# A change to a kernel

A Trainium2 kernel in raw Bass. Each change is traced through the code before it is run; then its result is given, and at the end why.

## The inputs

The reference program's inputs, by name, type and shape:

~~~text
x: float32 [16, 128, 128]
cond_1024: float32 [16, 128]
L0_cond_Wx: float32 [128, 512]
L0_cond_Wh: float32 [128, 512]
L0_cond_b: float32 [512]
L0_attn_W_theta: float32 [32, 128]
L0_attn_W_phi: float32 [32, 128]
L0_attn_W_g: float32 [128, 128]
L0_cond2_Wx: float32 [128, 512]
L0_cond2_Wh: float32 [128, 512]
L0_cond2_b: float32 [512]
L0_ffn_W1: float32 [128, 512]
L0_ffn_b1: float32 [512]
L0_ffn_W2: float32 [512, 128]
L0_ffn_b2: float32 [128]
~~~

## The kernel

This version passes the check below. Parts that the changes do not touch are left out, as marked.

~~~python
import math
from contextlib import ExitStack
import concourse.bass as bass
from concourse import mybir
def build(nc, x, cond, l1_wx, l1_wh, l1_b, w_theta, w_phi, w_g,
          l2_wx, l2_wh, l2_b, f_w1, f_b1, f_w2, f_b2, out):
    f32 = mybir.dt.float32
    bf16 = mybir.dt.bfloat16
    f16 = mybir.dt.float16
    ALU = mybir.AluOpType
    ACT = mybir.ActivationFunctionType
    NB, T, D = x.shape
    H = D
    LAT = w_theta.shape[0]
    P = 128
    CH = P // NB
    NCH = T // CH
    ITER = NCH // 2
    STEPS = 2 * CH
    NJ = f_w1.shape[1] // P
    WARM1 = [0, 0, 0, 0, 1, 3, 1, 3]
    WARM2 = [1, 1, 0, 1, 1, 1, 1, 1]
    GI, GF, GO, GG = range(4)
    GATES = [GF, GG, GI, GO]
# ... lines 25 to 30 stand in the diff
            return ctx.enter_context(nc.sbuf_tensor(name, shape, dt))
        def ps(name):
            return ctx.enter_context(nc.psum_tensor(name, [P, 512], f32))
        def sem(name):
            return ctx.enter_context(nc.semaphore(name))
        x_rows = sb("x_rows", [P, 2, D])
        xT = sb("xT", [P, NCH + 1, P])
        x2T = sb("x2T", [P, NCH + 1, P])
        xin = sb("xin", [P, 2, P])
        xres = sb("xres", [P, 2, P])
        ident = sb("ident", [P, P])
        ones = sb("ones", [P, P])
        wx = [sb(f"wx{n}", [P, 4 * H]) for n in (1, 2)]
        wh = [sb(f"wh{n}", [P, 4 * H]) for n in (1, 2)]
# ... lines 45 to 52 stand in the diff
        w1 = sb("w1", [P, NJ * P])
        w2 = sb("w2", [P, NJ, D])
        b1 = sb("b1", [P, NJ])
        b2 = sb("b2", [P, D])
        fgate = sb("fgate", [P, NB])
        ogate = sb("ogate", [P, NB])
        scan = sb("scan", [P, 98])
        h_hi = sb("h_hi", [P, STEPS, NB], f16)
        h_lo = sb("h_lo", [P, STEPS, NB], f16)
        warm = sb("warm", [P, 1])
        warm_w = sb("warm_w", [P, P], bf16)
        warm_x = sb("warm_x", [P, 512], bf16)
        zeros = sb("zeros", [P, 2 * P], bf16)
        ring = sb("ring", [P, STEPS, NB])
        hist = sb("hist", [P, NCH, P])
        rows = sb("rows", [P, 2, 2 * D])
        rows_t = sb("rows_t", [P, NB, 2 * D])
        rows0 = sb("rows0", [P, D])
        proj_at = sb("proj_at", [P, D])
        queries = sb("queries", [P, 2 * P])
# ... lines 73 to 78 left out
        gibank = [ps("gibank0"), ps("gibank1")]
        fobank = [ps("fobank0"), ps("fobank1")]
        cell = ps("cell")
        bankU, bankV, bankY = ps("bankU"), ps("bankV"), ps("bankY")
        c_scan, tanhc = cell[:, 0:3 * NB], cell[:, 3 * NB:4 * NB]
        c_psum = c_scan.rearrange("p (b k) -> p b k", k=3)[:, :, 2]
# ... lines 85 to 88 left out
        weights2_loaded = sem("weights2_loaded")
        cond_loaded = sem("cond_loaded")
        rows_loaded = [sem("rows_loaded0"), sem("rows_loaded1")]
        x_transposed = sem("x_transposed")
        xT_kept = sem("xT_kept")
# ... lines 94 to 100 left out
        wx_ready = sem("wx_ready")
        wh_ready = sem("wh_ready")
        bias_ready = sem("bias_ready")
        wx1_loaded = sem("wx1_loaded")
        wh1_loaded = sem("wh1_loaded")
        bias1_loaded = sem("bias1_loaded")
        bias2_cleared = sem("bias2_cleared")
        set2_ready = sem("set2_ready")
        h0_kept = sem("h0_kept")
        rows_kept = sem("rows_kept")
        f_ready = [sem("f_ready1"), sem("f_ready2")]
        gi_ready = [sem("gi_ready1"), sem("gi_ready2")]
        o_ready = [sem("o_ready1"), sem("o_ready2")]
        f_done = [sem("f_done1"), sem("f_done2")]
# ... lines 115 to 120 stand in the diff
        lo_ready = [sem("lo_ready1"), sem("lo_ready2")]
        parts_ready = [sem("parts_ready1"), sem("parts_ready2")]
        hist_done = sem("hist_done")
# ... lines 124 to 129 left out
        queries_ready = sem("queries_ready")
        queries_kept = sem("queries_kept")
        scores_ready = sem("scores_ready")
        scores_kept = sem("scores_kept")
# ... lines 134 to 136 left out
        x2_first = sem("x2_first")
        x2_done = sem("x2_done")
        xin_loaded = [sem("xin_loaded0"), sem("xin_loaded1")]
        xres_loaded = [sem("xres_loaded0"), sem("xres_loaded1")]
        x2_projected = sem("x2_projected")
        hidden_ready = sem("hidden_ready")
# ... lines 143 to 146 left out
        y_stored = [sem("y_stored0"), sem("y_stored1")]
        block = ctx.enter_context(nc.Block())
        def gate_cols(g):
# ... lines 150 to 174 stand in the diff
            sp.wait_ge(bias1_cleared, 1)
            sp.dma_start(bias[0][0:1, :], l1_b.unsqueeze(0)).then_inc(bias1_loaded, 16)
            sp.dma_start(cond_rows[:], cond).then_inc(cond_loaded, 16)
            sp.dma_start(x_rows[:, 1, :], x_ctb[1]).then_inc(rows_loaded[1], 16)
            sp.sem_inc(rows_moved[0], 32)
            sp.sem_inc(rows_moved[1], 16)
            def move_rows(c, slot):
                sp.wait_ge(rows_kept, c + 3)
                sp.dma_start(rows_t[c * CH:(c + 1) * CH, :, :], rows[:, slot, :]).then_inc(rows_moved[slot], 16)
            for c in range(NCH):
                if c < NCH - 1:
                    sp.wait_ge(x_transposed, c + 1)
                    sp.dma_start(x_rows[:, c % 2, :], x_ctb[min(c + 2, NCH - 1)]).then_inc(rows_loaded[c % 2], 16)
# ... lines 188 to 190 left out
            sp.sem_inc(y_stored[0], 16)
            sp.sem_inc(y_stored[1], 32)
            for slot in range(2):
                sp.sem_inc(xres_loaded[slot], 16)
                sp.sem_inc(xin_loaded[slot], 16)
            sp.wait_ge(x2_done, NB // 4)
            def bring(i, half):
                c = i * 2 + half
                sp.wait_ge(y_ready, c)
                sp.dma_start(xres[:, half:half + 1, :], x2T[:, bass.ds(c, 1), :]).then_inc(xres_loaded[half], 16)
                sp.wait_ge(x2_projected, c)
                sp.dma_start(xin[:, 1 - half:2 - half, :], x2T[:, bass.ds(c + 1, 1), :]
                             ).then_inc(xin_loaded[1 - half], 16)
            def store(c, slot, count):
                sp.wait_ge(y_copied, count + 1)
                sp.dma_start(out_tb[c], y_sb[:, slot, :]).then_inc(y_stored[slot], 16)
            sp.dma_start(xres[:, 1, :], x2T[:, 1, :]).then_inc(xres_loaded[1], 16)
            store(0, 0, 2)
            with sp.Fori(1, ITER) as i:
# ... lines 210 to 212 left out
                sp.dma_start(out_tb[bass.ds(c1, 1)].rearrange("o t b d -> (o t) b d"), y_sb[:, 1, :]
                             ).then_inc(y_stored[1], 16)
                bring(i, 1)
                c2 = sp.snap(i * 2)
                sp.wait_ge(y_copied, c2 + 3)
                sp.dma_start(out_tb[bass.ds(c2, 1)].rearrange("o t b d -> (o t) b d"), y_sb[:, 0, :]
                             ).then_inc(y_stored[0], 16)
# ... lines 220 to 226 stand in the diff
            pool.wait_ge(ident_ready, 1)
            nc.gpsimd.affine_select(out=ident[:], in_=ident[:], compare_op=ALU.not_equal, fill=1.0, base=0,
                                    pattern=[[-1, P]], channel_multiplier=1).then_inc(ident_ready, 1)
# ... lines 230 to 232 left out
            pool.dma_start(wtp[0:LAT, 1, :], w_phi).then_inc(attn_w_loaded, 16)
            pool.dma_start(wg_rows[:], w_g).then_inc(attn_w_loaded, 16)
            nc.gpsimd.memset(bias[1][:], 0.0).then_inc(bias2_cleared, 1)
# ... lines 236 to 253 stand in the diff
        UP_BANKS = [bankU, cell, gibank[0], fobank[0]]
        @block.tensor
        def _(pe):
            def gate_out(p, g):
                if g in (GF, GO):
                    c0 = P * (g == GO)
                    return fobank[p][:, c0:c0 + P]
                return gibank[p][:, 0:2 * P].rearrange("p (t g b) -> p t g b", g=2, b=NB)[:, :, GINNER.index(g), :]
            def step_out(p, t, g):
                if g in (GF, GO):
                    c0 = P * (g == GO) + NB * t
                    return fobank[p][:, c0:c0 + NB]
                c0 = (2 * t + GINNER.index(g)) * NB
                return gibank[p][:, c0:c0 + NB]
# ... lines 268 to 274 stand in the diff
                                        start=False, stop=False, skip_group_check=True)
# ... lines 276 to 300 stand in the diff
            keep_warm(bankV, 4)
            pe.wait_ge(consts_ready, 2)
            pe.wait_ge(ident_ready, 2)
            pe.wait_ge(rows_loaded[0], 16)
            nc.tensor.transpose(bankU[:, 0:P], x_rows[:, 0, :], ident[:]).then_inc(x_transposed, 1)
# ... lines 306 to 329 stand in the diff
            def score_products(c0, keys, q0, n):
                return nc.tensor.matmul(bankY[:, 2 * P + c0:2 * P + c0 + n], keys, queries[:, q0:q0 + n],
                                        start=True, stop=True)
# ... lines 333 to 367 stand in the diff
            last_keys = ring[:, CH:STEPS, :].rearrange("p t b -> p (t b)")
# ... lines 369 to 383 stand in the diff
                for k in range(2):
                    last = nc.tensor.matmul(OUTER_BANKS[q % len(OUTER_BANKS)][:, P * k:P * k + P],
                                            rows_t[:, 2 * q + k, 0:D], rows_t[:, 2 * q + k, D:2 * D],
                                            start=True, stop=True)
                last.then_inc(outer_ready, 1)
            hist_b = hist[:, 2:NCH, :].rearrange("p c (t b) -> p b (c t)", b=NB)
            LATE = T - STEPS
            def attend_quad(q):
                pe.wait_ge(p_kept, 2 * q + 2)
                if q >= 2:
                    pe.wait_ge(x2_done, q - 1)
                elif q == 1:
                    pe.wait_ge(p_kept, NB // 2)
                for k in range(4):
                    last = nc.tensor.matmul((bankV, bankY)[q % 2][:, LATE * k:LATE * k + LATE],
                                            p_batch[:, 4 * q + k, :],
                                            hist_b[:, 4 * q + k, :], start=True, stop=True)
                last.then_inc(late_attn_ready, 1)
            def ffn_up(half, j, bank=bankU):
                return nc.tensor.matmul(bank[:, P * j:P * j + P],
                                        w1[:, j * P:j * P + P],
                                        ring[:, CH * half:CH * half + CH, :].rearrange("p t b -> p (t b)"),
                                        start=True, stop=True)
            def ffn_down(j):
                return nc.tensor.matmul(bankY[:, 0:D], relu[:, j, :], w2[:, j, :], start=False, stop=(j == NJ - 1))
# ... lines 409 to 415 stand in the diff
                    score_products(0, last_keys, P, P)
                    score_products(P, hist[:, 0, :], P, P).then_inc(scores_ready, 1)
                if s == 1:
                    for g in GATES:
                        bias_gate(1, 1, g)
                if s == 2:
                    pe.wait_ge(scores_kept, NCH + 2)
                    pe.wait_ge(rows0_kept, 1)
                    early_attention(rows[:, 0, D:2 * D], 0, P, P)
                    early_attention(rows0[:], P, P, P).then_inc(early_attn_ready, 1)
                    keep_warm(bankU, 1)
                if s == 3:
                    pe.wait_ge(rows_moved[1], 16 * (ITER + 1))
                    pe.wait_ge(rows_moved[0], 16 * (ITER + 2))
# ... lines 430 to 432 left out
                if s == 4:
                    pe.wait_ge(x2_first, 2)
                if s in (4, 5, 6, 7):
                    last = project_gate(1, 1, GATES[s - 4], x2T[:, 1, :])
                if s == 7:
                    last.then_inc(x2_projected, 1)
# ... lines 439 to 442 left out
                if s == 11:
                    for j in range(NJ):
                        last = ffn_up(0, j)
                    last.then_inc(hidden_ready, 2)
                if s == 12:
                    pe.wait_ge(x2_done, NB // 4)
                    residual(x2T[:, 0, :])
                    for g in GATES:
                        last = project_gate(1, 0, g, x2T[:, 2, :])
                    last.then_inc(x2_projected, 1)
# ... lines 453 to 459 left out
                    ffn_down(3).then_inc(y_ready, 2)
                if s >= 13:
                    keep_warm(bankV, 1 + 2 * (s == 15))
# ... lines 463 to 469 stand in the diff
                            ffn_up(1 - p, j)
                    if t == 1:
                        for j in range(2, 4):
                            last = ffn_up(1 - p, j)
                        last.then_inc(hidden_ready, 1)
# ... lines 475 to 488 left out
                    if t in (2, 3, 6, 7):
                        g = {2: GF, 3: GG, 6: GI, 7: GO}[t]
                        bias_gate(1, 1 - p, g)
                        last = project_gate(1, 1 - p, g, xin[:, 1 - p, :])
                    if t == 7:
                        last.then_inc(x2_projected, 1)
                    keep_warm(bankV, WARM2[t])
# ... lines 496 to 502 stand in the diff
                if j % 2 == 0:
                    pe.wait_ge(relu_done, 4 * NCH + 1 + j // 2)
                else:
                    pe.wait_ge(relu_act_done, 1 + j // 2)
                last = ffn_down(j)
            last.then_inc(y_ready, 1)
        @block.scalar
        def _(act):
            act.dma_start(wh[0][:], l1_wh).then_inc(wh1_loaded, 16)
# ... lines 512 to 523 stand in the diff
            nc.scalar.mul(proj[:, 1, :], bankY[:, P:2 * P], 1.0 / H_UNIT).then_inc(rows_kept, 1)
            def step(layer, s, n):
                p, t = s // CH, s % CH
# ... lines 527 to 540 stand in the diff
            def keep_rows(slot, i, c, bank=bankY):
# ... lines 542 to 561 stand in the diff
                if s == 0:
                    act.wait_ge(rows0_ready, 1)
                    nc.scalar.copy(rows0[:], bankU[:, 0:D]).then_inc(rows0_kept, 1)
                if s in (3, 4, 5, 6):
                    for q in (2 * s - 6, 2 * s - 5):
                        act.wait_ge(outer_ready, q + 1)
                        nc.scalar.copy(p_batch[:, 2 * q:2 * q + 2, :].rearrange("p a n -> p (a n)"),
                                       OUTER_BANKS[q % 2][:, 0:2 * D]).then_inc(p_kept, 1)
# ... lines 570 to 572 left out
            for j in (1, 3):
                act.wait_ge(hidden_ready, NCH + 1 + j)
                nc.scalar.activation(relu[:, j, :], UP_BANKS[j][:, P * j:P * j + P], ACT.Relu,
                                     bias=b1[:, j:j + 1]).then_inc(relu_act_done, 1)
        @block.vector
        def _(dve):
            nc.vector.memset(bias[0][:], 0.0).then_inc(bias1_cleared, 1)
            nc.vector.memset(warm_w[:], 1.0)
# ... lines 581 to 601 stand in the diff
            dve.wait_ge(wh_ready, 1)
            split_wh(dve, nc.vector, 0)
            def step(layer, s, n):
                n1 = n + 1
                dve.wait_ge(f_done[layer], n1)
# ... lines 607 to 621 stand in the diff
                nc.vector.tensor_tensor(out=scores[:, 0:n], in0=bankY[:, 2 * P:2 * P + n], in1=same_batch[:, 0:n],
# ... lines 623 to 654 stand in the diff
            dve.sem_inc(relu_done, 4)
            def relu_block(j, bank=bankU):
                nc.vector.tensor_scalar(relu[:, j, :], bank[:, P * j:P * j + P],
                                        b1[:, j:j + 1], 0.0, ALU.add, ALU.max).then_inc(relu_done, 1)
            for s in range(STEPS):
                step(1, s, s)
                if s == 0:
                    dve.wait_ge(scores_ready, NCH + 2)
# ... lines 663 to 674 left out
                if s == 15:
                    dve.wait_ge(y_stored[0], 16)
                    dve.wait_ge(y_ready, 2)
                    nc.vector.tensor_tensor(out=y_sb[:, 0, :], in0=bankY[:, 0:D], in1=b2[:],
                                            op=ALU.add).then_inc(y_copied, 1)
            with dve.Fori(1, ITER) as i:
                for s in range(STEPS):
# ... lines 682 to 691 left out
                    if t == 6:
                        dve.wait_ge(y_stored[1 - p], i * 16 + 16)
                        dve.wait_ge(y_ready, c + 1)
                        nc.vector.tensor_tensor(out=y_sb[:, 1 - p, :], in0=bankY[:, 0:D], in1=b2[:],
                                                op=ALU.add).then_inc(y_copied, 1)
# ... lines 697 to 699 left out
            dve.wait_ge(y_stored[1], 16 * ITER + 16)
            dve.wait_ge(y_ready, NCH + 1)
            nc.vector.tensor_tensor(out=y_sb[:, 1, :], in0=bankY[:, 0:D], in1=b2[:], op=ALU.add).then_inc(y_copied, 1)
# ... lines 703 to 720 left out
~~~

## The check

Each version is built for the chip and then run in the instruction-level simulator with its race detector on. The run must end, and the outputs must be finite and agree with the reference within bounds. A version can fail by a data race, a semaphore race, a deadlock, NaN or inf, wrong values, a read of memory that it has not written, or a refusal by the build. The simulator fills memory that was never written with NaN and refuses most reads of bytes that still belong to an earlier tile. The race detector takes semaphore waits and drains, with what follows from them, as order. Queue order serves between TensorE's matmuls and transposes, except in the row-tile case below; on another engine it does not order a compute instruction's write after an earlier compute instruction's read, whatever the distance. It also counts as data races, when nothing orders them, two engines on one PSUM bank and 32-partition quadrant, reads included; two matmuls from different row tiles of one tiling mode into one bank and quadrant; and two Pool instructions in which different Q7 cores both read or both write the same 16 partitions, the cores being counted from each operand's start partition. A wait on an engine's compute instruction covers its earlier compute instructions. Most reads of SBUF or PSUM bytes last written under another tensor's name are refused, padding included.

## Change 1, to the kernel above

~~~diff
--- before.py
+++ after.py
@@ -25,6 +25,10 @@
     GINNER = [GG, GI]
     H_UNIT = 2.0 ** 15
     SC_OUT = 1.0 / math.sqrt(D)
+    W_UNIT = 2.0 ** 13
+    LEAST = 2.0 ** -40
+    i32 = mybir.dt.int32
+    EXPONENT = 0x7F800000
     ctx = ExitStack()
     with ctx:
         def sb(name, shape, dt=f32):
@@ -45,8 +49,19 @@
         bias = [sb(f"bias{n}", [P, 4 * H]) for n in (1, 2)]
         cond_rows = sb("cond_rows", [NB, H])
         h0 = sb("h0", [P, NB])
-        wh_parts = [sb(f"wh_parts{n}", [P, 3, 4 * H], bf16) for n in (1, 2)]
-        wh_rest = [sb(f"wh_rest{n}", [P, 4 * H]) for n in (1, 2)]
+        h0_scaled = [sb(f"h0_scaled{n}", [P, NB]) for n in (1, 2)]
+        w_most = [sb(f"w_most{n}", [P, 1]) for n in (1, 2)]
+        w_diag = sb("w_diag", [P, P])
+        w_top = sb("w_top", [P, 1])
+        w_pow = sb("w_pow", [P, 1])
+        w_inv = sb("w_inv", [P, 1])
+        units = sb("units", [P, 4])
+        exponent = sb("exponent", [P, 1], i32)
+        scale = [sb(f"scale{n}", [P, 4]) for n in (1, 2)]
+        ones_z = sb("ones_z", [P, P])
+        wh_parts = [sb(f"wh_parts{n}", [P, 2, 4 * H], f16) for n in (1, 2)]
+        wh_rest = sb("wh_rest", [P, 4 * H])
+        whf = [sb(f"whf{n}", [P, H]) for n in (1, 2)]
         wtp = sb("wtp", [P, 2, D])
         wg_rows = sb("wg_rows", [P, D])
         proj = sb("proj", [P, 2, D])
@@ -115,6 +130,14 @@
         gi_done = [sem("gi_done1"), sem("gi_done2")]
         tanh_done = [sem("tanh_done1"), sem("tanh_done2")]
         fc_done = [sem("fc_done1"), sem("fc_done2")]
+        c_cleared = sem("c_cleared")
+        scale_made = [sem("scale_made1"), sem("scale_made2")]
+        top_ready = [sem("top_ready1"), sem("top_ready2")]
+        wh2_loaded = sem("wh2_loaded")
+        units_set = sem("units_set")
+        ring_cleared = sem("ring_cleared")
+        ones_z_ready = sem("ones_z_ready")
+        h0_ready = sem("h0_ready")
         c_ready = [sem("c_ready1"), sem("c_ready2")]
         h_ready = [sem("h_ready1"), sem("h_ready2")]
         hi_ready = [sem("hi_ready1"), sem("hi_ready2")]
@@ -150,25 +173,33 @@
             return slice(g * H, (g + 1) * H)
         x_ctb = x.rearrange("b (c t) d -> c t b d", t=CH)
         out_tb = out.rearrange("b (c t) d -> c t b d", t=CH)
+        def z_of(layer):
+            return scale[layer][:, 0:1]
+        def z_half(layer):
+            return scale[layer][:, 1:2]
+        def w_scale(layer):
+            return scale[layer][:, 2:3]
+        def x_scale(layer):
+            return scale[layer][:, 3:4]
         def split_wh(eng, e, layer):
-            done, w, parts, rest = parts_ready[layer], wh[layer], wh_parts[layer], wh_rest[layer]
-            e.tensor_scalar(parts[:, 0, :], w[:], 1.0 / H_UNIT, None, ALU.mult).then_inc(done, 1)
-            eng.wait_ge(done, 1)
+            done, w, parts = parts_ready[layer], wh[layer], wh_parts[layer]
+            e.tensor_scalar(whf[layer][:], w[:, gate_cols(GF)], w_scale(layer), None, ALU.mult).then_inc(done, 1)
+            e.tensor_scalar(parts[:, 0, :], w[:], w_scale(layer), None, ALU.mult).then_inc(done, 1)
             if layer == 0:
-                e.scalar_tensor_tensor(out=rest[:], in0=w[:], scalar=1.0 / H_UNIT, in1=parts[:, 0, :],
+                eng.wait_ge(done, 2)
+                e.scalar_tensor_tensor(out=parts[:, 1, :], in0=w[:], scalar=w_scale(layer), in1=parts[:, 0, :],
                                        op0=ALU.mult, op1=ALU.subtract).then_inc(done, 1)
             else:
-                e.tensor_scalar(rest[:], w[:], 1.0 / H_UNIT, None, ALU.mult).then_inc(done, 1)
-                eng.wait_ge(done, 2)
-                e.tensor_tensor(out=rest[:], in0=rest[:], in1=parts[:, 0, :], op=ALU.subtract).then_inc(done, 1)
-            eng.wait_ge(done, 2 + layer)
-            e.tensor_copy(parts[:, 1, :], rest[:]).then_inc(done, 1)
-            eng.wait_ge(done, 3 + layer)
-            e.tensor_tensor(out=parts[:, 2, :], in0=rest[:], in1=parts[:, 1, :], op=ALU.subtract).then_inc(done, 1)
-        def start_h(layer):
-            nc.vector.memset(h_hi[:, STEPS - 1, :], 0.0).then_inc(hi_ready[layer], 1)
-            nc.vector.memset(h_lo[:, STEPS - 1, :], 0.0).then_inc(lo_ready[layer], 1)
-            nc.vector.memset(c_psum, 0.0).then_inc(fc_done[layer], 1)
+                e.tensor_scalar(wh_rest[:], w[:], w_scale(layer), None, ALU.mult).then_inc(done, 1)
+                eng.wait_ge(done, 3)
+                e.tensor_tensor(out=parts[:, 1, :], in0=wh_rest[:], in1=parts[:, 0, :],
+                                op=ALU.subtract).then_inc(done, 1)
+        PARTS = [3, 4]
+        def clear_c(layer):
+            nc.vector.memset(c_psum, 0.0).then_inc(c_cleared, 1)
+            nc.vector.wait_ge(c_cleared, layer + 1)
+        def at(eng, value):
+            return value if isinstance(value, int) else eng.snap(value)
         @block.sync
         def _(sp):
             sp.dma_start(x_rows[:, 0, :], x_ctb[0]).then_inc(rows_loaded[0], 16)
@@ -220,7 +251,7 @@
             store(NCH - 1, 1, NCH + 1)
             for slot in range(2):
                 sp.wait_ge(y_stored[slot], 16 * (NCH // 2 + 1 + slot))
-        SET2 = 1 + 3 + 1
+        SET2 = 1 + 1 + 1 + 2 + 2 + 1
         @block.gpsimd
         def _(pool):
             nc.gpsimd.memset(ident[:], 0.0).then_inc(ident_ready, 1)
@@ -236,18 +267,25 @@
             pool.wait_ge(bias2_cleared, 1)
             pool.dma_start(bias[1][0:1, :], l2_b.unsqueeze(0)).then_inc(weights2_loaded, 16)
             pool.dma_start(wx[1][:], l2_wx).then_inc(weights2_loaded, 16)
-            pool.dma_start(wh[1][:], l2_wh).then_inc(weights2_loaded, 16)
+            pool.dma_start(wh[1][:], l2_wh).then_inc(wh2_loaded, 16)
             pool.dma_start(w1[:], f_w1).then_inc(weights2_loaded, 16)
             pool.dma_start(w2[:], f_w2.rearrange("(j p) d -> p j d", p=P)).then_inc(weights2_loaded, 16)
             pool.dma_start(b1[:], f_b1.rearrange("(j p) -> p j", p=P),
                            allow_slow_non_contiguous=True).then_inc(weights2_loaded, 16)
             pool.dma_start(b2[:], f_b2.unsqueeze(0).broadcast_to([P, D])).then_inc(weights2_loaded, 16)
             nc.gpsimd.memset(x2T[:, NCH, :], 0.0).then_inc(set2_ready, 1)
-            pool.wait_ge(weights2_loaded, 112)
-            for w in (wx[1], wh[1], bias[1]):
-                nc.gpsimd.tensor_scalar(w[:, gate_cols(GG)], w[:, gate_cols(GG)], 2.0, None,
+            pool.wait_ge(weights2_loaded, 96)
+            nc.gpsimd.tensor_scalar(w1[:], w1[:], 1.0 / H_UNIT, None, ALU.mult).then_inc(set2_ready, 1)
+            pool.wait_ge(scale_made[1], 1)
+            nc.gpsimd.tensor_scalar(wh[1][:, gate_cols(GG)], wh[1][:, gate_cols(GG)], 2.0, None,
+                                    ALU.mult).then_inc(set2_ready, 1)
+            pool.wait_ge(scale_made[1], 7)
+            for w in (wx[1], bias[1]):
+                nc.gpsimd.tensor_scalar(w[:, 0:3 * H], w[:, 0:3 * H], x_scale(1), None, ALU.mult).then_inc(set2_ready, 1)
+                nc.gpsimd.tensor_scalar(w[:, gate_cols(GG)], w[:, gate_cols(GG)], x_scale(1), 2.0, ALU.mult,
                                         ALU.mult).then_inc(set2_ready, 1)
-            nc.gpsimd.tensor_scalar(w1[:], w1[:], 1.0 / H_UNIT, None, ALU.mult).then_inc(set2_ready, 1)
+            pool.wait_ge(h0_kept, 1)
+            nc.gpsimd.tensor_scalar(h0_scaled[1][:], h0[:], x_scale(1), None, ALU.mult).then_inc(set2_ready, 1)
             pool.wait_ge(set2_ready, SET2)
             split_wh(pool, nc.gpsimd, 1)
         OUTER_BANKS = [bankU, bankY]
@@ -268,7 +306,8 @@
             def moving(tile, g):
                 return tile if g in (GF, GO) else tile.rearrange("p (t b) -> p t b", b=NB)
             def bias_gate(layer, p, g):
-                return nc.tensor.matmul(gate_out(p, g), bias[layer][:, gate_cols(g)], moving(ones[:, :], g),
+                return nc.tensor.matmul(gate_out(p, g), bias[layer][:, gate_cols(g)],
+                                        moving((ones_z, ones)[layer][:, :], g),
                                         start=g in (GF, GG), stop=False, skip_group_check=True)
             def project_gate(layer, p, g, tile):
                 return nc.tensor.matmul(gate_out(p, g), wx[layer][:, gate_cols(g)], moving(tile, g),
@@ -276,25 +315,30 @@
             def keep_warm(bank, n):
                 for _ in range(n):
                     nc.tensor.matmul(bank[:, :], warm_w[:], warm_x[:], start=True, stop=True)
-            def initial(layer):
-                for g in GATES:
-                    nc.tensor.matmul(step_out(0, 0, g), wh[layer][:, gate_cols(g)], h0[:], start=False, stop=True,
-                                     skip_group_check=True)
+            def initial(layer, g):
+                return nc.tensor.matmul(step_out(0, 0, g), wh[layer][:, gate_cols(g)], h0_scaled[layer][:], start=False,
+                                        stop=True, skip_group_check=True)
+            def top_product(layer, out):
+                pe.wait_ge(scale_made[layer], 2)
+                nc.tensor.matmul(out, ones[:], w_diag[:], start=True, stop=True).then_inc(top_ready[layer], 1)
             def step(layer, s, count):
                 p, t = s // CH, s % CH
                 def passes(h, gs):
                     for g in gs:
-                        for part in range(3):
+                        for part in range(2):
                             last = nc.tensor.matmul(step_out(p, t, g), wh_parts[layer][:, part, gate_cols(g)],
                                                     h[:, (s - 1) % STEPS, :],
                                                     start=False, stop=True, skip_group_check=True)
                     return last
+                pe.wait_ge(h_ready[layer], count)
+                nc.tensor.matmul(step_out(p, t, GF), whf[layer][:], ring[:, (s - 1) % STEPS, :],
+                                 start=False, stop=True, skip_group_check=True).then_inc(f_ready[layer], 1)
                 pe.wait_ge(hi_ready[layer], count)
-                passes(h_hi, [GF, GG, GI, GO])
+                passes(h_hi, [GG, GI])
                 pe.wait_ge(lo_ready[layer], count)
-                passes(h_lo, [GF]).then_inc(f_ready[layer], 1)
                 passes(h_lo, [GG, GI]).then_inc(gi_ready[layer], 1)
-                pe.wait_ge(f_done[layer], count)
+                pe.wait_ge(f_done[layer], count + 1)
+                passes(h_hi, [GO])
                 passes(h_lo, [GO]).then_inc(o_ready[layer], 1)
             first_two = hist[:, 0:2, :].rearrange("p c n -> p (c n)")
             pe.wait_ge(consts_ready, 1)
@@ -306,24 +350,36 @@
             pe.wait_ge(batch_ready, 1)
             nc.tensor.matmul(bankY[:, P:2 * P], batch_of[:], batch_of[:], start=True, stop=True)
             keep_warm(bankV, 1)
-            nc.tensor.matmul(bankV[:, 0:2 * P], warm_w[:], zeros[:], start=True, stop=True, skip_group_check=True)
-            pe.wait_ge(bias_ready, 1)
-            for g in GATES:
-                bias_gate(0, 0, g)
             pe.wait_ge(cond_loaded, 16)
             nc.tensor.transpose(bankY[:, 0:NB], cond_rows[:], ident[0:NB, 0:NB]).then_inc(cond_transposed, 1)
-            pe.wait_ge(xT_kept, 1)
-            pe.wait_ge(wx_ready, 1)
-            for g in GATES:
-                project_gate(0, 0, g, xT[:, 0, :])
+            keep_warm(bankV, 2)
+            top_product(0, gibank[1][:, 0:P])
             pe.wait_ge(h0_kept, 1)
-            pe.wait_ge(wh_ready, 1)
-            initial(0)
             pe.wait_ge(attn_w_loaded, 48)
             nc.tensor.matmul(bankY[:, 0:P], wtp[:, 1, :], wtp[:, 0, :], start=True, stop=True)
             nc.tensor.matmul(bankY[:, 2 * P:3 * P], wtp[:, 0, :], wtp[:, 1, :], start=True, stop=True)
             nc.tensor.transpose(bankY[:, P:2 * P], wg_rows[:], ident[:]).then_inc(proj_ready, 1)
-            pe.wait_ge(parts_ready[0], 4)
+            nc.tensor.matmul(bankV[:, 0:2 * P], warm_w[:], zeros[:], start=True, stop=True, skip_group_check=True)
+            pe.wait_ge(bias_ready, 1)
+            pe.wait_ge(ones_z_ready, 1)
+            for g in GATES[0:3]:
+                bias_gate(0, 0, g)
+                if g == GF:
+                    pe.wait_ge(xT_kept, 1)
+                    pe.wait_ge(wx_ready, 1)
+                project_gate(0, 0, g, xT[:, 0, :])
+                if g == GF:
+                    pe.wait_ge(h0_ready, 1)
+                    pe.wait_ge(wh_ready, 1)
+                last = initial(0, g)
+                if g == GF:
+                    last.then_inc(f_ready[0], 1)
+            last.then_inc(gi_ready[0], 1)
+            pe.wait_ge(f_done[0], 1)
+            bias_gate(0, 0, GO)
+            project_gate(0, 0, GO, xT[:, 0, :])
+            initial(0, GO).then_inc(o_ready[0], 1)
+            pe.wait_ge(ring_cleared, 2)
             def row_products(half, bank):
                 nc.tensor.matmul(bank[:, 0:2 * D], ring[:, CH * half:CH * half + CH, :].rearrange("p t b -> p (t b)"),
                                  proj[:].rearrange("p a n -> p (a n)"), start=True, stop=True).then_inc(rows_ready, 1)
@@ -333,35 +389,47 @@
             def early_attention(values, c0, q0, n):
                 return nc.tensor.matmul(bankV[:, q0:q0 + n], values, scores[:, c0:c0 + n],
                                         start=False, stop=True, skip_group_check=True)
-            with pe.Fori(0, ITER) as i:
+            def beside1(i, s):
+                p, t = s // CH, s % CH
+                if t == 0:
+                    pe.wait_ge(rows_loaded[1 - p], i * 16 + 16 * (p + 1))
+                    nc.tensor.transpose(bankU[:, 0:P], x_rows[:, 1 - p, :], ident[:]).then_inc(x_transposed, 1)
+                    pe.wait_ge(rows_kept, i * 2 + (p + 1))
+                    row_products(1 - p, bankY)
+                if t in (0, 1):
+                    for g in (GATES[0:1], GATES[1:])[t]:
+                        bias_gate(0, 1 - p, g)
+                if t == 2:
+                    pe.wait_ge(xT_kept, i * 2 + (p + 2))
+                    nc.tensor.matmul(bankU[:, 0:2 * P], proj_at[:], first_two, start=True, stop=True
+                                     ).then_inc(queries_ready, 1)
+                if t == 4:
+                    pe.wait_ge(queries_kept, i * 2 + (p + 1))
+                    pe.wait_ge(rows_kept, i * 2 + (p + 2))
+                    score_products(0, ring[:, CH * (1 - p):CH * (2 - p), :].rearrange("p t b -> p (t b)"), 0, 2 * P
+                                   ).then_inc(scores_ready, 1)
+                if t in (2, 3):
+                    rhs = xT[:, bass.ds(i * 2 + (p + 1), 1), :].rearrange("p c n -> p (c n)")
+                    for g in (GATES[0:1], GATES[1:])[t - 2]:
+                        project_gate(0, 1 - p, g, rhs)
+                if t == 6:
+                    pe.wait_ge(scores_kept, i * 2 + (p + 1))
+                    early_attention(rows[:, p, D:2 * D], 0, 0, 2 * P)
+                keep_warm(bankU, WARM1[t])
+            for s in range(STEPS):
+                if s > 0:
+                    if s == 1:
+                        pe.wait_ge(parts_ready[0], PARTS[0])
+                    step(0, s, s)
+                if s == 13:
+                    pe.wait_ge(scale_made[1], 3)
+                beside1(0, s)
+                if s == 12:
+                    top_product(1, bankU[:, 2 * P:3 * P])
+            with pe.Fori(1, ITER) as i:
                 for s in range(STEPS):
-                    p, t = s // CH, s % CH
-                    step(0, s, i * STEPS + (s + 1))
-                    if t == 0:
-                        pe.wait_ge(rows_loaded[1 - p], i * 16 + 16 * (p + 1))
-                        nc.tensor.transpose(bankU[:, 0:P], x_rows[:, 1 - p, :], ident[:]).then_inc(x_transposed, 1)
-                        pe.wait_ge(rows_kept, i * 2 + (p + 1))
-                        row_products(1 - p, bankY)
-                    if t in (0, 1):
-                        for g in (GATES[0:1], GATES[1:])[t]:
-                            bias_gate(0, 1 - p, g)
-                    if t == 2:
-                        pe.wait_ge(xT_kept, i * 2 + (p + 2))
-                        nc.tensor.matmul(bankU[:, 0:2 * P], proj_at[:], first_two, start=True, stop=True
-                                         ).then_inc(queries_ready, 1)
-                    if t == 4:
-                        pe.wait_ge(queries_kept, i * 2 + (p + 1))
-                        pe.wait_ge(rows_kept, i * 2 + (p + 2))
-                        score_products(0, ring[:, CH * (1 - p):CH * (2 - p), :].rearrange("p t b -> p (t b)"), 0, 2 * P
-                                       ).then_inc(scores_ready, 1)
-                    if t in (2, 3):
-                        rhs = xT[:, bass.ds(i * 2 + (p + 1), 1), :].rearrange("p c n -> p (c n)")
-                        for g in (GATES[0:1], GATES[1:])[t - 2]:
-                            project_gate(0, 1 - p, g, rhs)
-                    if t == 6:
-                        pe.wait_ge(scores_kept, i * 2 + (p + 1))
-                        early_attention(rows[:, p, D:2 * D], 0, 0, 2 * P)
-                    keep_warm(bankU, WARM1[t])
+                    step(0, s, i * STEPS + s)
+                    beside1(i, s)
             pe.wait_ge(set2_ready, SET2)
             for g in GATES:
                 bias_gate(1, 0, g)
@@ -369,15 +437,19 @@
             pe.wait_ge(h_ready[0], T)
             score_products(0, last_keys, 0, P).then_inc(scores_ready, 1)
             row_products(1, bankU)
-            initial(1)
+            for g in GATES:
+                initial(1, g)
             pe.wait_ge(scores_kept, NCH + 1)
             pe.wait_ge(rows_kept, NCH + 2)
             early_attention(rows[:, 0, D:2 * D], 0, 0, P).then_inc(early_attn_ready, 1)
             pe.wait_ge(x2_first, 1)
-            for g in GATES:
-                last = project_gate(1, 0, g, x2T[:, 0, :])
-            last.then_inc(x2_projected, 1)
-            pe.wait_ge(parts_ready[1], 5)
+            project_gate(1, 0, GF, x2T[:, 0, :]).then_inc(f_ready[1], 1)
+            project_gate(1, 0, GG, x2T[:, 0, :])
+            project_gate(1, 0, GI, x2T[:, 0, :]).then_inc(gi_ready[1], 1)
+            pe.wait_ge(f_done[1], 1)
+            project_gate(1, 0, GO, x2T[:, 0, :]).then_inc(o_ready[1], 1)
+            pe.sem_inc(x2_projected, 1)
+            pe.wait_ge(parts_ready[1], PARTS[1])
             def outer_pair(q):
                 if q >= 2:
                     pe.wait_ge(p_kept, q - 1)
@@ -409,7 +481,8 @@
             def residual(x2):
                 return nc.tensor.matmul(bankY[:, 0:D], x2, ident[:], start=True, stop=False)
             for s in range(STEPS):
-                step(1, s, s + 1)
+                if s > 0:
+                    step(1, s, s)
                 if s == 0:
                     nc.tensor.matmul(bankU[:, 0:D], hist[:, 0, :], proj[:, 1, :], start=True, stop=True
                                      ).then_inc(rows0_ready, 1)
@@ -463,7 +536,7 @@
             with pe.Fori(1, ITER) as i:
                 for s in range(STEPS):
                     p, t = s // CH, s % CH
-                    step(1, s, i * STEPS + (s + 1))
+                    step(1, s, i * STEPS + s)
                     c = i * 2 + p
                     if t == 0:
                         for j in range(2):
@@ -496,7 +569,7 @@
             pe.wait_ge(xres_loaded[1], 16 * (ITER + 1))
             pe.wait_ge(y_copied, NCH + 1)
             residual(xres[:, 1, :])
-            pe.wait_ge(h_ready[1], T)
+            pe.wait_ge(hi_ready[1], T)
             for j in range(NJ):
                 ffn_up(1, j, UP_BANKS[j]).then_inc(hidden_ready, 1)
             for j in range(NJ):
@@ -512,12 +585,13 @@
             act.dma_start(wx[0][:], l1_wx).then_inc(wx1_loaded, 16)
             act.wait_ge(ident_ready, 2)
             nc.scalar.activation(warm[:], ident[:, 0:1], ACT.Sigmoid)
-            act.wait_ge(x_transposed, 1)
-            nc.scalar.copy(xT[:, 0, :], bankU[:, 0:P]).then_inc(xT_kept, 1)
             act.wait_ge(cond_transposed, 1)
             nc.scalar.copy(h0[:], bankY[:, 0:NB])
             nc.scalar.copy(same_batch[:].rearrange("p (c n) -> p c n", c=2),
                            bankY[:, P:2 * P].unsqueeze(1).broadcast_to([P, 2, P])).then_inc(h0_kept, 1)
+            act.wait_ge(scale_made[0], 7)
+            act.wait_ge(x_transposed, 1)
+            nc.scalar.mul(xT[:, 0, :], bankU[:, 0:P], x_scale(0)).then_inc(xT_kept, 1)
             act.wait_ge(proj_ready, 1)
             nc.scalar.mul(proj[:, 0, :], bankY[:, 0:P], SC_OUT / H_UNIT ** 2)
             nc.scalar.mul(proj_at[:], bankY[:, 2 * P:3 * P], SC_OUT / H_UNIT ** 2)
@@ -527,14 +601,14 @@
                 n1 = n + 1
                 act.wait_ge(f_ready[layer], n1)
                 nc.scalar.activation(fgate[:], fobank[p][:, NB * t:NB * t + NB],
-                                     ACT.Sigmoid).then_inc(f_done[layer], 1)
+                                     ACT.Sigmoid, scale=z_of(layer)).then_inc(f_done[layer], 1)
                 act.wait_ge(gi_ready[layer], n1)
                 nc.scalar.activation(gi_slots,
                                      gibank[p][:, 2 * NB * t:2 * NB * (t + 1)].rearrange("p (g b) -> p g b", g=2),
-                                     ACT.Tanh, scale=0.5).then_inc(gi_done[layer], 1)
+                                     ACT.Tanh, scale=z_half(layer)).then_inc(gi_done[layer], 1)
                 act.wait_ge(o_ready[layer], n1)
                 nc.scalar.activation(ogate[:], fobank[p][:, P + NB * t:P + NB * t + NB],
-                                     ACT.Sigmoid).then_inc(tanh_done[layer], 1)
+                                     ACT.Sigmoid, scale=z_of(layer)).then_inc(tanh_done[layer], 1)
                 act.wait_ge(c_ready[layer], n1)
                 nc.scalar.activation(tanhc, c_psum, ACT.Tanh,
                                      scale=0.5).then_inc(tanh_done[layer], 1)
@@ -542,20 +616,26 @@
                 act.wait_ge(rows_moved[slot], i * 16 + 16)
                 act.wait_ge(rows_ready, c + 1)
                 nc.scalar.copy(rows[:, slot, :], bank[:, 0:2 * D]).then_inc(rows_kept, 1)
-            with act.Fori(0, ITER) as i:
+            def beside1(i, s):
+                p, t = s // CH, s % CH
+                if t == 1:
+                    c = at(act, i * 2 + (p + 1))
+                    act.wait_ge(x_transposed, i * 2 + (p + 2))
+                    nc.scalar.mul(xT[:, bass.ds(c, 1), :].rearrange("p c n -> p (c n)"),
+                                  bankU[:, 0:P], x_scale(0)).then_inc(xT_kept, 1)
+                if t == 2:
+                    keep_rows(p, i, i * 2 + p)
+                if t == 3:
+                    act.wait_ge(queries_ready, i * 2 + (p + 1))
+                    nc.scalar.copy(queries[:], bankU[:, 0:2 * P]).then_inc(queries_kept, 1)
+            for s in range(STEPS):
+                step(0, s, s)
+                beside1(0, s)
+            with act.Fori(1, ITER) as i:
                 for s in range(STEPS):
                     step(0, s, i * STEPS + s)
-                    p, t = s // CH, s % CH
-                    if t == 1:
-                        c = act.snap(i * 2 + (p + 1))
-                        act.wait_ge(x_transposed, i * 2 + (p + 2))
-                        nc.scalar.copy(xT[:, bass.ds(c, 1), :].rearrange("p c n -> p (c n)"),
-                                       bankU[:, 0:P]).then_inc(xT_kept, 1)
-                    if t == 2:
-                        keep_rows(p, i, i * 2 + p)
-                    if t == 3:
-                        act.wait_ge(queries_ready, i * 2 + (p + 1))
-                        nc.scalar.copy(queries[:], bankU[:, 0:2 * P]).then_inc(queries_kept, 1)
+                    beside1(i, s)
+            act.wait_ge(scale_made[1], 7)
             keep_rows(0, ITER, NCH, bankU)
             for s in range(STEPS):
                 step(1, s, s)
@@ -581,21 +661,55 @@
             nc.vector.memset(warm_x[:], 1.0).then_inc(consts_ready, 1)
             nc.vector.memset(ones[:], 1.0)
             nc.vector.memset(zeros[:], 0.0).then_inc(consts_ready, 1)
-            nc.vector.memset(ring[:, CH:STEPS, :], 0.0)
-            nc.vector.memset(hist[:, 0:2, :], 0.0)
+            nc.vector.memset(ring[:, CH:STEPS, :], 0.0).then_inc(ring_cleared, 1)
+            nc.vector.memset(hist[:, 0:2, :], 0.0).then_inc(ring_cleared, 1)
+            for k, unit in enumerate((1.0 / (W_UNIT * H_UNIT), 0.5 / (W_UNIT * H_UNIT),
+                                     0.5 * W_UNIT, 0.5 * W_UNIT * H_UNIT)):
+                nc.vector.memset(units[:, k:k + 1], unit).then_inc(units_set, 1)
+            nc.vector.memset(exponent[:], EXPONENT).then_inc(units_set, 1)
             dve.wait_ge(ident_ready, 2)
             nc.vector.tensor_copy(batch_of[:].rearrange("p (t b) -> p t b", b=NB),
                                   ident[0:NB, 0:NB].unsqueeze(1).broadcast_to([NB, CH, NB])).then_inc(batch_ready, 1)
             nc.vector.memset(scan[:], 1.0).then_inc(scan_set, 1)
             dve.wait_ge(scan_set, 1)
             nc.vector.memset(scan_mul.rearrange("p (b k) -> p b k", k=3)[:, :, 0], 0.0).then_inc(scan_set, 1)
-            start_h(0)
+            clear_c(0)
+            def most_of(layer, loaded):
+                dve.wait_ge(loaded, 16)
+                nc.vector.tensor_reduce(w_most[layer][:], wh[layer][:], axis=mybir.AxisListType.X, op=ALU.max,
+                                        apply_absolute_value=True).then_inc(scale_made[layer], 1)
+            def spread_most(layer):
+                dve.wait_ge(scale_made[layer], 1)
+                nc.vector.tensor_scalar(w_diag[:], ident[:], w_most[layer][:], LEAST, ALU.mult,
+                                        ALU.max).then_inc(scale_made[layer], 1)
+            def scale_from(layer, top):
+                dve.wait_ge(top_ready[layer], 1)
+                nc.vector.tensor_reduce(w_top[:], top, axis=mybir.AxisListType.X, op=ALU.max
+                                        ).then_inc(scale_made[layer], 1)
+                dve.wait_ge(scale_made[layer], 3)
+                nc.vector.tensor_tensor(out=w_pow[:].bitcast(i32), in0=w_top[:].bitcast(i32), in1=exponent[:],
+                                        op=ALU.bitwise_and).then_inc(scale_made[layer], 1)
+                dve.wait_ge(scale_made[layer], 4)
+                nc.vector.tensor_scalar(scale[layer][:, 0:2], units[:, 0:2], w_pow[:], None,
+                                        ALU.mult).then_inc(scale_made[layer], 1)
+                nc.vector.tensor_tensor(out=w_inv[:].bitcast(i32), in0=w_pow[:].bitcast(i32), in1=exponent[:],
+                                        op=ALU.bitwise_xor).then_inc(scale_made[layer], 1)
+                dve.wait_ge(scale_made[layer], 6)
+                nc.vector.tensor_scalar(scale[layer][:, 2:4], units[:, 2:4], w_inv[:], None,
+                                        ALU.mult).then_inc(scale_made[layer], 1)
+            dve.wait_ge(units_set, 5)
+            most_of(0, wh1_loaded)
+            spread_most(0)
+            nc.vector.tensor_scalar(wh[0][:, gate_cols(GG)], wh[0][:, gate_cols(GG)], 2.0, None,
+                                    ALU.mult).then_inc(wh_ready, 1)
+            scale_from(0, gibank[1][:, 0:P])
+            dve.wait_ge(scale_made[0], 7)
+            nc.vector.tensor_scalar(ones_z[:], ones[:], x_scale(0), None, ALU.mult).then_inc(ones_z_ready, 1)
             dve.wait_ge(bias1_loaded, 16)
             nc.vector.tensor_scalar(bias[0][:, gate_cols(GG)], bias[0][:, gate_cols(GG)], 2.0, None,
                                     ALU.mult).then_inc(bias_ready, 1)
-            dve.wait_ge(wh1_loaded, 16)
-            nc.vector.tensor_scalar(wh[0][:, gate_cols(GG)], wh[0][:, gate_cols(GG)], 2.0, None,
-                                    ALU.mult).then_inc(wh_ready, 1)
+            dve.wait_ge(h0_kept, 1)
+            nc.vector.tensor_scalar(h0_scaled[0][:], h0[:], x_scale(0), None, ALU.mult).then_inc(h0_ready, 1)
             dve.wait_ge(wx1_loaded, 16)
             nc.vector.tensor_scalar(wx[0][:, gate_cols(GG)], wx[0][:, gate_cols(GG)], 2.0, None,
                                     ALU.mult).then_inc(wx_ready, 1)
@@ -607,15 +721,15 @@
                 nc.vector.tensor_tensor(out=fc_slots, in0=fgate[:], in1=c_psum,
                                         op=ALU.mult).then_inc(fc_done[layer], 1)
                 dve.wait_ge(gi_done[layer], n1)
-                dve.wait_ge(fc_done[layer], n + 2)
+                dve.wait_ge(fc_done[layer], n1)
                 nc.vector.tensor_tensor_scan(out=c_scan, data0=scan_mul, data1=scan_add, initial=0.0,
                                              op0=ALU.mult, op1=ALU.add).then_inc(c_ready[layer], 1)
                 dve.wait_ge(tanh_done[layer], n * 2 + 2)
+                nc.vector.scalar_tensor_tensor(out=ring[:, s, :], in0=tanhc, scalar=H_UNIT, in1=ogate[:],
+                                               op0=ALU.mult, op1=ALU.mult).then_inc(h_ready[layer], 1)
                 nc.vector.scalar_tensor_tensor(out=h_hi[:, s, :], in0=tanhc, scalar=H_UNIT, in1=ogate[:],
                                                op0=ALU.mult, op1=ALU.mult).then_inc(hi_ready[layer], 1)
-                nc.vector.scalar_tensor_tensor(out=ring[:, s, :], in0=tanhc, scalar=H_UNIT, in1=ogate[:],
-                                               op0=ALU.mult, op1=ALU.mult).then_inc(h_ready[layer], 1)
-                dve.wait_ge(h_ready[layer], n1)
+                dve.wait_ge(hi_ready[layer], n1)
                 nc.vector.tensor_tensor(out=h_lo[:, s, :], in0=ring[:, s, :], in1=h_hi[:, s, :],
                                         op=ALU.subtract).then_inc(lo_ready[layer], 1)
             def keep_scores(n):
@@ -623,32 +737,45 @@
                                         op=ALU.mult).then_inc(scores_kept, 1)
             def early_x2(c):
                 dve.wait_ge(early_attn_ready, c + 1)
-                nc.vector.tensor_tensor(out=x2T[:, c, :], in0=bankV[:, P * c:P * c + P], in1=xT[:, c, :],
-                                        op=ALU.add).then_inc(x2_first, 1)
-            with dve.Fori(0, ITER) as i:
+                nc.vector.scalar_tensor_tensor(out=x2T[:, c, :], in0=xT[:, c, :], scalar=z_of(0),
+                                               in1=bankV[:, P * c:P * c + P], op0=ALU.mult, op1=ALU.add
+                                               ).then_inc(x2_first, 1)
+            def beside1(i, s):
+                p, t = s // CH, s % CH
+                if t == 5:
+                    dve.wait_ge(scores_ready, i * 2 + (p + 1))
+                    keep_scores(2 * P)
+                if t == CH - 1:
+                    c = at(dve, i * 2 + p)
+                    nc.vector.tensor_copy(hist[:, bass.ds(c, 1), :].rearrange("p c n -> p (c n)"),
+                                          ring[:, CH * p:CH * p + CH, :].rearrange("p t b -> p (t b)")
+                                          ).then_inc(hist_done, 1)
+            for s in range(STEPS):
+                step(0, s, s)
+                beside1(0, s)
+                if s == 8:
+                    most_of(1, wh2_loaded)
+                if s == 9:
+                    spread_most(1)
+                if s == 12:
+                    scale_from(1, bankU[:, 2 * P:3 * P])
+            with dve.Fori(1, ITER) as i:
                 for s in range(STEPS):
                     step(0, s, i * STEPS + s)
-                    p, t = s // CH, s % CH
-                    if t == 5:
-                        dve.wait_ge(scores_ready, i * 2 + (p + 1))
-                        keep_scores(2 * P)
-                    if t == CH - 1:
-                        c = dve.snap(i * 2 + p)
-                        nc.vector.tensor_copy(hist[:, bass.ds(c, 1), :].rearrange("p c n -> p (c n)"),
-                                              ring[:, CH * p:CH * p + CH, :].rearrange("p t b -> p (t b)")
-                                              ).then_inc(hist_done, 1)
+                    beside1(i, s)
             dve.wait_ge(scores_ready, NCH + 1)
             keep_scores(P)
-            dve.wait_ge(lo_ready[0], T + 1)
-            start_h(1)
+            dve.wait_ge(lo_ready[0], T)
+            clear_c(1)
             early_x2(0)
             dve.wait_ge(set2_ready, SET2)
             def late_x2(q):
                 dve.wait_ge(late_attn_ready, q + 1)
-                nc.vector.tensor_tensor(out=late(x2T)[:, 4 * q:4 * q + 4],
-                                        in0=(bankV, bankY)[q % 2][:, 0:4 * (T - STEPS)].rearrange(
-                                            "p (b c t) -> p b c t", b=4, t=CH),
-                                        in1=late(xT)[:, 4 * q:4 * q + 4], op=ALU.add).then_inc(x2_done, 1)
+                nc.vector.scalar_tensor_tensor(out=late(x2T)[:, 4 * q:4 * q + 4],
+                                               in0=late(xT)[:, 4 * q:4 * q + 4], scalar=z_of(0),
+                                               in1=(bankV, bankY)[q % 2][:, 0:4 * (T - STEPS)].rearrange(
+                                                   "p (b c t) -> p b c t", b=4, t=CH),
+                                               op0=ALU.mult, op1=ALU.add).then_inc(x2_done, 1)
             def late(tile):
                 return tile[:, 2:NCH, :].rearrange("p c (t b) -> p b c t", b=NB)
             dve.sem_inc(y_copied, 2)
~~~

### Trace

1. Hunks in order.
- Constants: W_UNIT, LEAST, i32, EXPONENT.
- SBUF: `h0_scaled`, `w_most`, `w_diag`, `w_top`, `w_pow`, `w_inv`, `units`, `exponent`, `scale`, `ones_z`, `whf`; `wh_parts` becomes two f16 parts, `wh_rest` single.
- New semaphores: `c_cleared`, `scale_made`, `top_ready`, `wh2_loaded`, `units_set`, `ring_cleared`, `ones_z_ready`, `h0_ready`.
- `split_wh` rewritten, `start_h` becomes `clear_c`.
- Pool: `wh2_loaded`, 96, SET2, rescaled set 2.
- PE: `bias_gate`, `initial`, `top_product`, `step`, the preamble, `beside1` with peeled trips, layer-2 start, final wait.
- ACT: scales by pointer, `xT` scaled, peeled loop.
- DVE: scale chain, `step` order, `early_x2`/`late_x2`, peeled loop.

2. Space. `whf` adds 1 KiB and `w_diag`, `ones_z` 1 KiB; `wh_parts` loses 2 KiB and one `wh_rest` 2 KiB. SBUF does not grow. PSUM tensors are unchanged.

3. Scale arithmetic. `w_diag` holds max(ident*w_most, 2^-40), and the ones product gives each column its partition's maximum plus 127*2^-40. Masking with 0x7F800000 leaves pow = 2^k. XOR turns exponent e into 255-e, which is 2/pow; `0.5 * W_UNIT` times that is W_UNIT/pow. |w| is below 2*pow, so w_scale*w is below 2^14, and below 2^15 for the doubled GG columns: inside f16. z is pow/(2^13*2^15), and the gate sums carry exactly the inverse. `x_scale` multiplies `ones_z`, `xT`, `h0_scaled` in layer 1 and `wx`, `bias`, `h0_scaled` in layer 2. `early_x2` and `late_x2` undo `xT` with `z_of(0)`. The memset value 255*2^23 is exact in fp32. Values close.

4. `scale_made` counts: reduce 1, diag 2, top 3, and 4, `scale[0:2]` 5, xor 6, `scale[2:4]` 7. Each dependent operation waits for its producer; `units_set` gets 4+1 = 5. Can layer 2 overwrite `w_diag` while PE reads it? DVE passed `top_ready[0]` first. `w_top`, `w_pow`, `w_inv` were last read at 4, 6 and 7, and DVE waited for 7. The `wh[0]` doubling follows `dve.wait_ge(scale_made[layer], 1)`, so the reduction has read it.

5. Pool counts. `weights2_loaded` now has bias, wx, w1, w2, b1, b2: 6*16 = 96. set2: x2T, w1, wh GG, two for wx, two for bias, h0: 8 = SET2. `wh[1]` is touched after `scale_made[1]` 1, which implies `wh2_loaded`. `split_wh(1)` gives 1, 2, 3, 4, matching PARTS[1]; layer 1 gives 3, matching PARTS[0]. The subtraction waits for 3 on Pool, the wait the Trainium skill's GPSIMD page asks for between dependent Pool instructions.

6. Preamble, as a possible cycle. DVE needs `wh1_loaded` and then PE's `top_product(0)`; PE reaches that after `cond_transposed` without waiting for ACT's `h0_kept`. ACT copies h0, then waits `scale_made[0]` 7, then writes `xT`. PE issues the proj products after `h0_kept`, so `proj_ready` comes before any `xT_kept` wait. DVE's `h0_kept` wait is met before ACT's scale wait. PE waits `f_done[0]` 1; ACT reaches step(0,0) after the proj copies. No cycle.

7. PSUM in the preamble. `gibank[1]` receives the top and DVE reads it; the first later write is GG at t=1, behind `ones_z_ready`. bankU is overwritten at s=0 after `xT_kept`. bankY gets row products after `rows_kept` 1, which covers ACT's reads for proj. GF starts fobank and GG starts gibank; GO joins later with start=False onto clear bits and overwrites, the behaviour the skill's PSUM page gives.

8. `step`, first trips. h_ready becomes n+1 at DVE step n. PE s=1 waits 1 and reads `ring[0]`; s=16 waits 16 and reads ring[15]; the last waits T-1. Does ACT's read of GF collide with PE? PE meanwhile writes only gibank, and touches GO after `f_done` count+1. At the next step fobank is written after `h_ready`, which follows the sigmoid of GO through `tanh_done`. DVE still reads tanhc for `h_hi` when PE starts GF, but PE uses fobank and ACT reads fobank, so cell stays DVE's. ACT overwrites `ogate` only after `o_ready`, which follows `lo_ready`, so the `h_hi` read is over.

9. DVE's `fc_done` wait n1: the extra increment of `start_h` is gone, so n1 is this step's product. `h_lo` reads `ring` and `h_hi` after `hi_ready` n1, which covers the earlier ring write. `lo_ready` T agrees with one increment per step. `clear_c` waits for its own memset.

10. Top product of layer 2. At s=12 queries have been copied from bankU (`queries_kept` 2) before it; DVE wrote `w_diag` at s=9. PE then does step 13 and waits `scale_made[1]` 3 before `keep_warm(bankU, 3)`, so DVE has read the bank. DVE waits `top_ready` after step 12, whose completion PE needs for step 13; the product is issued earlier. No cycle.

11. The last wait becomes `hi_ready[1]` T. `UP_BANKS` contains cell, and DVE's `h_hi` write is its last read of tanhc, so this wait releases the bank.

12. Layer-2 start. step(1,0) and its waits are gone: bankU, bankY and bankV are covered by `rows_kept` NCH+2, `scores_kept` NCH+1 and `x2_first` 1. `f_ready[1]`, `gi_ready[1]`, `o_ready[1]` each get one. `pe.sem_inc(x2_projected, 1)` is not tied to a matmul's completion; SP's first wait in the loop is for 2, so it needs the increment at s=7, attached to a later matmul. That closes on the PE queue.

13. Operands. `late_x2` becomes `scalar_tensor_tensor` with b, c, t free dimensions. Its strides are 1, 128 and 16 with CH=8, so c and t form one run of step 16; only one tensor input is in PSUM. Whether the builder minds three written dimensions the Trainium skill does not say. All other scalars are [P,1] fp32 pointers; the bitwise operations act on bitcast views of the same tensors.

14. Left-out lines might hold waits on `hi_ready` or `weights2_loaded`; nothing printed shows one. The riskiest new access is `top_product(1)` in bankU, closed by `pe.wait_ge(scale_made[1], 3)`. No fault was found; the remaining doubt is the build's view of `late_x2`. A pass is expected.

Verdict before the run: it passes the check (chance of passing: 77 in 100).

### Result

The version passed the check.

## Why change 1 passed

A near version failed with a data race:

~~~text
PsumBankConflict: PSUM bank conflict (core 0): PE WRITE(cell) and the earlier DVE READ(cell) both use PSUM bank 4, partitions 0-31, and nothing orders them: the earlier instruction is DVE instruction #1433 and engine PE is only synchronized with DVE instructions through #1432.
[cut]
~~~

From that version to this one:

~~~diff
--- before.py
+++ after.py
@@ -570,5 +570,5 @@
             pe.wait_ge(y_copied, NCH + 1)
             residual(xres[:, 1, :])
-            pe.wait_ge(h_ready[1], T)
+            pe.wait_ge(hi_ready[1], T)
             for j in range(NJ):
                 ffn_up(1, j, UP_BANKS[j]).then_inc(hidden_ready, 1)
~~~

The near version differs only at the last upward projection. `UP_BANKS` puts block 1 in `cell`, the bank that holds `tanhc`. The change turns the DVE order round: `ring[:, s, :]` is now written first and raises `h_ready`, then `h_hi[:, s, :]` is written, reads `tanhc` again and raises `hi_ready`. In the kernel before the change `h_hi` came first, so `pe.wait_ge(h_ready[1], T)` covered both reads. After the change only `pe.wait_ge(hi_ready[1], T)` does; `hi_ready[1]` rises once per step, so T means the last `h_hi`.

The near version kept `h_ready[1]` there. The message has PE writing `cell` against the earlier DVE read #1433, with PE synchronized only through #1432: likely #1432 is the last `ring` write and #1433 the last `h_hi` write. The message does not print the instructions.

The deciding rule is in the check's text: a wait on an engine's compute instruction covers its earlier compute instructions, not later ones, and two engines on one PSUM bank and quadrant race when nothing orders them. The Trainium skill's PSUM page also calls such an overlap a hardware error. Inside the loops PE writes only `fobank` and `gibank` for the gates, so the earlier release by `h_ready` is safe there.

The trace in hindsight. The forecast was right. Step 11 decided it: it names `cell` in `UP_BANKS`, the last `tanhc` read and the `hi_ready[1]` wait, which is the pair the near version's run points to. Step 13 is false in "All other scalars are [P,1] fp32 pointers": `LEAST`, `H_UNIT` and the 2.0 factors are immediates. Step 5 overstates the GPSIMD page, which asks for that wait where a different Q7 core wrote the partitions; here every operand starts at partition 0, so each core reads what it wrote itself. Recounted and true: 96 for `weights2_loaded`, 8 for SET2, PARTS 3 and 4, `scale_made` 7. Step 12's "SP's first wait in the loop is for 2" rests partly on left-out lines, since the call for the first half is not printed. The pass settles step 13's doubt about the build accepting `late_x2`.

To carry over. When a change swaps two instructions that read the same PSUM bank, look up every wait on the semaphore of the one that used to be last, and check that a later writer of the bank now waits for the new last reader.
